# A change to a kernel

A Trainium2 kernel in Tile for eight cores. Each change is traced through the code before it is run; then its result is given, and at the end why.

## The inputs

From the reference program:

~~~python
kernel_name = 'mk_adaln_d1_jaxref_r2_a84835'
~~~

The reference program's inputs, by name, type and shape, before any split over the cores:

~~~text
L0_attn_x: bfloat16 [4, 2048, 512]
L0_attn_W_kv_down: bfloat16 [512, 128]
L0_attn_W_k_up: bfloat16 [128, 512]
L0_attn_W_v_up: bfloat16 [128, 512]
L0_attn_W_q: bfloat16 [512, 512]
L0_attn_W_q_rope: bfloat16 [512, 32]
L0_attn_W_k_rope: bfloat16 [128, 32]
L0_attn_W_o: bfloat16 [512, 512]
L0_ffn_W_r: bfloat16 [512, 512]
L0_ffn_W_k: bfloat16 [512, 512]
L0_ffn_W_v: bfloat16 [512, 512]
L0_ffn_mu_r: bfloat16 [512]
L0_ffn_mu_k: bfloat16 [512]
L0_c: bfloat16 [4, 512]
L0_wmod: bfloat16 [512, 3072]
~~~

## The kernel

This version passes the check below.

~~~python
import numpy as np
import concourse.bass as bass
from concourse import mybir
F32 = mybir.dt.float32
BF16 = mybir.dt.bfloat16
ACT = mybir.ActivationFunctionType
OP = mybir.AluOpType
T = 2048
D = 512
NH = 16
def input_shard_spec():
    return {
        "L0_attn_x": (("core_a", "core_b"), None, None),
        "L0_c": (("core_a", "core_b"), None),
    }
def _tables():
    inv = 1.0 / 10000.0 ** (np.arange(0, 32, 2, dtype=np.float32) / 32)
    fr = np.outer(np.arange(T, dtype=np.float32), inv.astype(np.float32)).astype(np.float32)
    cos, sin = np.cos(fr).T, np.sin(fr).T
    cs = np.concatenate([cos, cos, -sin, sin], axis=0).astype(np.float32)
    sel = np.zeros((2, 128, 2), np.float32)
    sel[0, :, 0] = 1.0
    sel[1, :, 1] = 1.0
    return np.ascontiguousarray(cs), sel
def kernel(tc, ins, outs):
    nc = tc.nc
    out = outs[0]
    x_d = ins["L0_attn_x"]
    cs_np, sel_np = _tables()
    cs_d = nc.inline_tensor(cs_np, name="rope_cs")
    sel_d = nc.inline_tensor(sel_np, name="half_sel")
    pid = nc.partition_id()
    half = pid % 2
    peer = pid + 1 - 2 * half
    offs = [512 * half, 512 * (3 - half), 512 * (1 - half), 1024 * (1 - half)]
    from contextlib import ExitStack
    with ExitStack() as st:
        E = st.enter_context
        cst = E(tc.tile_pool(name="cst", bufs=1))
        tmp = E(tc.tile_pool(name="tmp", bufs=2))
        ptp = E(tc.tile_pool(name="ptp", bufs=4))
        post = E(tc.tile_pool(name="post", bufs=1))
        ps_s = E(tc.tile_pool(name="ps_s", bufs=2, space=bass.MemoryType.PSUM))
        ps_a = E(tc.tile_pool(name="ps_a", bufs=1, space=bass.MemoryType.PSUM))
        ps_m = E(tc.tile_pool(name="ps_m", bufs=2, space=bass.MemoryType.PSUM))
        dr = E(tc.tile_pool(name="dr", bufs=1, space=bass.MemoryType.DRAM))
        cnt = [0]
        def mtile(shape, dt=F32):
            cnt[0] += 1
            return ps_m.tile(shape, dt, tag="m", name=f"m{cnt[0]}")
        x_own = cst.tile([128, 8, D], BF16, name="x_own")
        tabs = {}
        sel = cst.tile([128, 2], F32, name="sel")
        def xsrc(j):
            return x_d[0, bass.ds(offs[j], 512), :].rearrange("(t p) d -> p t d", p=128)
        nc.sync.dma_start(out=x_own[:, 0:4, :], in_=xsrc(0))
        cT = cst.tile([128, 4], BF16, name="cT")
        nc.scalar.dma_start(out=cT[:], in_=ins["L0_c"][:, :].rearrange("o (k p) -> p (o k)", p=128))
        wm_v = ins["L0_wmod"][:, :].rearrange("(k p) n -> p k n", p=128)
        def load_w(name, key, cols, eng):
            t = cst.tile([128, 4, cols], BF16, name=name)
            eng.dma_start(out=t[:], in_=ins[key][:, :].rearrange("(k p) n -> p k n", p=128))
            return t
        wms = {}
        def load_wm(n, eng):
            wms[n] = tmp.tile([128, 4, 512], BF16, tag="ld", name=f"wm{n}", bufs=4)
            eng.dma_start(out=wms[n][:], in_=wm_v[:, :, 512 * n:512 * (n + 1)])
        load_wm(0, nc.scalar)
        load_wm(1, nc.scalar)
        wkvd = load_w("wkvd", "L0_attn_W_kv_down", 128, nc.sync)
        wku = cst.tile([128, 512], BF16, name="wku")
        nc.sync.dma_start(out=wku[:], in_=ins["L0_attn_W_k_up"][:, :])
        wvu = cst.tile([128, 512], BF16, name="wvu")
        nc.sync.dma_start(out=wvu[:], in_=ins["L0_attn_W_v_up"][:, :])
        wkr = cst.tile([128, 64], BF16, name="wkr")
        nc.sync.dma_start(out=wkr[:, 0:32], in_=ins["L0_attn_W_k_rope"][:, :])
        wqr = cst.tile([128, 4, 64], BF16, name="wqr")
        nc.sync.dma_start(out=wqr[:, :, 0:32], in_=ins["L0_attn_W_q_rope"][:, :].rearrange("(k p) n -> p k n", p=128))
        wq = load_w("wq", "L0_attn_W_q", 512, nc.sync)
        nc.sync.dma_start(out=sel[:], in_=sel_d[bass.ds(half, 1), :, :].rearrange("o p n -> p (o n)"))
        def load_tab(j):
            tabs[j] = tmp.tile([64, 512], F32, tag="tab", name=f"tab{j}")
            nc.sync.dma_start(out=tabs[j][:], in_=cs_d[:, bass.ds(offs[j], 512)])
        load_tab(0)
        load_tab(1)
        nc.sync.dma_start(out=x_own[:, 4:8, :], in_=xsrc(1))
        xt = {0: x_own[:, 0:4, :], 1: x_own[:, 4:8, :]}
        wo = load_w("wo", "L0_attn_W_o", 512, nc.sync)
        muk = cst.tile([128, 4], BF16, name="muk")
        mur = cst.tile([128, 4], BF16, name="mur")
        nc.sync.dma_start(out=muk[:], in_=ins["L0_ffn_mu_k"][:].rearrange("(k p) -> p k", p=128))
        nc.sync.dma_start(out=mur[:], in_=ins["L0_ffn_mu_r"][:].rearrange("(k p) -> p k", p=128))
        ident = cst.tile([128, 128], BF16, name="ident")
        nc.gpsimd.memset(ident[:], 0.0)
        nc.gpsimd.affine_select(out=ident[:], in_=ident[:], compare_op=OP.not_equal, fill=1.0, base=0, pattern=[[-1, 128]], channel_multiplier=1)
        mhalf = cst.tile([128, 8], F32, name="mhalf")
        nc.gpsimd.memset(mhalf[:], -0.5)
        nc.vector.tensor_copy(wkr[:, 32:48], wkr[:, 16:32])
        nc.vector.tensor_copy(wkr[:, 48:64], wkr[:, 0:16])
        nc.vector.tensor_copy(wqr[:, :, 32:48], wqr[:, :, 16:32])
        nc.vector.tensor_copy(wqr[:, :, 48:64], wqr[:, :, 0:16])
        cth = cst.tile([128, 4], F32, name="cth")
        nc.scalar.activation(cth[:], cT[:], ACT.Tanh, scale=0.5)
        sT = cst.tile([128, 4], BF16, name="sT")
        ch = cst.tile([128, 4], F32, name="ch")
        nc.vector.tensor_scalar(ch[:], cT[:], 0.5, None, OP.mult)
        nc.vector.scalar_tensor_tensor(sT[:], cth[:], 1.0, ch[:], OP.add, OP.mult)
        sTb = cst.tile([128, 4, 128], BF16, name="sTb")
        nc.vector.tensor_copy(sTb[:], sT[:].unsqueeze(2).broadcast_to([128, 4, 128]))
        mods = cst.tile([128, 16], F32, name="mods")
        def colmods(n, dst0, plus):
            p = mtile([128, 4])
            for j in range(4):
                for k in range(4):
                    nc.tensor.matmul(p[:, j:j + 1], wms[n][:, k, 128 * j:128 * (j + 1)], sT[:, k:k + 1], start=(k == 0), stop=(k == 3))
            nc.vector.tensor_scalar(mods[:, dst0:dst0 + 4], p[:], plus, None, OP.add)
        colmods(0, 0, 0.0)
        colmods(1, 4, 1.0)
        gab = cst.tile([128, D], BF16, name="gab")
        gbb = cst.tile([128, D], BF16, name="gbb")
        wop = wo
        def gate_row(n, dst, k2):
            p = mtile([128, D])
            for k in range(4):
                nc.tensor.matmul(p[:], sTb[:, k, :], wms[n][:, k, :], start=(k == 0), stop=(k == 3))
            sg = post.tile([128, D], BF16, tag="d", name=f"sg{n}", bufs=2)
            nc.vector.tensor_scalar(sg[:], p[:], 0.0, 2.0, OP.is_ge, OP.mult)
            nc.vector.tensor_scalar(sg[:], sg[:], -1.0, None, OP.add)
            ab = post.tile([128, D], F32, tag="u", name=f"ab{n}")
            nc.vector.tensor_tensor(ab[:], p[:], sg[:], OP.mult)
            yield
            nc.vector.tensor_scalar(ab[:], ab[:], 0.25, k2, OP.max, OP.mult)
            nc.vector.tensor_tensor(dst[:], ab[:], sg[:], OP.mult)
            yield
        wT = {}
        def ffn_weight(name, key):
            nat = tmp.tile([128, 4, D], BF16, tag="ld", name=f"nat_{name}", bufs=4)
            nc.sync.dma_start(out=nat[:], in_=ins[key][:, :].rearrange("(k p) n -> p k n", p=128))
            t = cst.tile([128, 4, D], BF16, name=f"wT_{name}")
            wT[name] = t
            def step(c):
                def f():
                    p = mtile([128, 4, 128], BF16)
                    for k in range(4):
                        nc.tensor.transpose(p[:, k, :], nat[:, k, 128 * c:128 * (c + 1)], ident[:])
                    if name == "v":
                        nc.vector.tensor_tensor(t[:, c, :], p[:].rearrange("p a b -> p (a b)"), gbb[:], OP.mult)
                    else:
                        nc.vector.tensor_copy(t[:, c, :], p[:].rearrange("p a b -> p (a b)"))
                return f
            return [step(c) for c in range(4)]
        kp = cst.tile([128, 8, T], BF16, name="kp")
        qp = cst.tile([128, 8, 1024], BF16, name="qp")
        qf = qp
        vp = cst.tile([128, 16, NH, 33], BF16, name="vp")
        nc.gpsimd.memset(vp[:, :, :, 32:33], 1.0)
        ctx = [dict() for _ in range(4)]
        def evac(j, n, o, i):
            if j < 2 and n % 2 == 0:
                nc.scalar.copy(o, i)
            else:
                nc.vector.tensor_copy(o, i)
        def pro_h(j):
            x, cx = xt[j], ctx[j]
            mv = tmp.tile([128, 4, 2], F32, tag="mv", name=f"mv{j}")
            ve = tmp.tile([128, 4], F32, tag="ve", name=f"ve{j}")
            rs = tmp.tile([128, 4], F32, tag="rs", name=f"rs{j}")
            xn = tmp.tile([128, 4, D], BF16, tag="xn", name=f"xn{j}", bufs=1)
            for t in range(4):
                bs = tmp.tile([128, 6], F32, tag="bs", name=f"bs{j}_{t}")
                nc.vector.bn_stats(bs[:], x[:, t, :])
                nc.vector.bn_aggr(mv[:, t, :], bs[:])
                if t == 1 and j:
                    yield
            nc.vector.tensor_scalar(ve[:], mv[:, :, 1], 1e-5, None, OP.add)
            nc.gpsimd.tensor_tensor(rs[:], ve[:], mhalf[:, 0:4], OP.pow)
            yield
            for t in range(4):
                nc.vector.tensor_scalar(xn[:, t, :], x[:, t, :], mv[:, t, 0:1], rs[:, t:t + 1], OP.subtract, OP.mult)
            yield
            hT = tmp.tile([128, 4, 512], BF16, tag="hT", name=f"hT{j}")
            cx["hT"] = hT
            for c in range(4):
                p = mtile([128, 4, 128], BF16)
                for t in range(4):
                    nc.tensor.transpose(p[:, t, :], xn[:, t, 128 * c:128 * (c + 1)], ident[:])
                o = hT[:, c, :]
                i = p[:].rearrange("p a b -> p (a b)")
                if c % 2 == 0:
                    nc.scalar.activation(o, i, ACT.Identity, bias=mods[:, c:c + 1], scale=mods[:, 4 + c:5 + c])
                else:
                    nc.vector.tensor_scalar(o, i, mods[:, 4 + c:5 + c], mods[:, c:c + 1], OP.mult, OP.add)
                yield
            p = mtile([128, 512])
            for c in range(4):
                nc.tensor.matmul(p[:], wkvd[:, c, :], hT[:, c, :], start=(c == 0), stop=(c == 3))
            ck = tmp.tile([128, 512], BF16, tag="ck", name=f"ck{j}")
            nc.vector.tensor_copy(ck[:], p[:])
            cx["ck"] = ck
            yield
            incs[f"ck{j}"] = cc.remote_dma_broadcast_einops(gck[j], ck[:], remote_sem=cc.sems[10 + j], repeat="R p f -> S R p f")
        def pro_recv():
            for j in range(2):
                cc.wait_inc(cc.sems[10 + j], incs[f"ck{j}"], acquire=[gck[j]])
            for j, sl in ((3, 1 - half), (2, 0)):
                if j == 3:
                    load_tab(3)
                ck = tmp.tile([128, 512], BF16, tag="cko", name=f"ck{j}")
                src = gck_t[bass.ds(sl, 1), :, :, :] if j == 3 else gck_t[0:1, :, :, :]
                src = src.rearrange("a (b h) p f -> a b h p f", h=2)[:, bass.ds(pid // 2, 1), bass.ds(1 - half, 1)]
                nc.sync.dma_start(out=ck[:], in_=src.rearrange("a b h p f -> p (a b h f)"))
                ctx[j]["ck"] = ck
        def rope(which, j):
            cx, c0 = ctx[j], 512 * j
            p = mtile([128, 512])
            if which == "k":
                nc.tensor.matmul(p[0:64, :], wkr[:], cx["ck"][:], start=True, stop=True)
            else:
                for c in range(4):
                    nc.tensor.matmul(p[0:64, :], wqr[:, c, :], cx["hT"][:, c, :], start=(c == 0), stop=(c == 3))
            t1 = tmp.tile([32, 512], F32, tag="t1", name=f"t1{which}{j}", bufs=1)
            t2 = tmp.tile([32, 512], F32, tag="t2", name=f"t2{which}{j}", bufs=1)
            nc.vector.tensor_tensor(t1[:], p[0:32, :], tabs[j][0:32, :], OP.mult)
            nc.vector.tensor_tensor(t2[:], p[32:64, :], tabs[j][32:64, :], OP.mult)
            r = tmp.tile([32, 512], BF16, tag="rp", name=f"rp{which}{j}")
            nc.vector.tensor_tensor(r[:], t1[:], t2[:], OP.add)
            dst = kp if which == "k" else qp
            for a in (32, 96):
                nc.sync.dma_start(out=dst[a:a + 32, :, c0:c0 + 512], in_=r[:].unsqueeze(1).broadcast_to([32, 8, 512]))
        def up(which, j):
            cx, c0 = ctx[j], 512 * j
            u = tmp.tile([128, 4, 512], BF16, tag="up", name=f"up{which}{j}")
            for m in range(4):
                p = mtile([128, 512])
                if which == "k":
                    nc.tensor.matmul(p[:], wku[:, 128 * m:128 * (m + 1)], cx["ck"][:], start=True, stop=True)
                else:
                    for c in range(4):
                        nc.tensor.matmul(p[:], wq[:, c, 128 * m:128 * (m + 1)], cx["hT"][:, c, :], start=(c == 0), stop=(c == 3))
                evac(j, m, u[:, m, :], p[:])
                if m < 3:
                    yield
            dst = kp if which == "k" else qp
            for a in range(4):
                lo = 64 * (a % 2)
                nc.sync.dma_start(out=dst[lo:lo + 32, (a // 2)::2, c0:c0 + 512], in_=u[32 * a:32 * (a + 1), :, :])
            yield
        def pro_k(j):
            rope("k", j)
            yield
            yield from up("k", j)
        def pro_q(j):
            rope("q", j)
            yield
            yield from up("q", j)
        def pro_v(j):
            for t in range(4):
                p = mtile([128, 512])
                nc.tensor.matmul(p[:], ctx[j]["ck"][:, 128 * t:128 * (t + 1)], wvu[:], start=True, stop=True)
                evac(j, t, vp[:, 4 * j + t, :, 0:32], p[:].rearrange("p (h d) -> p h d", d=32))
                yield
        def s_qf(p):
            def f():
                t = tmp.tile([128, 512], BF16, tag="qft", name=f"qft{p}", bufs=1)
                nc.vector.tensor_scalar(t[:], qp[:, p, 512:1024], sel[:, 0:1], None, OP.mult)
                u = tmp.tile([128, 512], BF16, tag="qfu", name=f"qfu{p}", bufs=1)
                nc.vector.tensor_scalar(u[:], qp[:, p, 0:512], sel[:, 1:2], None, OP.mult)
                nc.vector.tensor_tensor(qf[:, p, 0:512], t[:], u[:], OP.add)
            return f
        olow = [cst.tile([128, NH, 33], F32, name=f"olow{i}") for i in range(4)]
        ohx = [cst.tile([128, NH, 33], F32, name=f"ohx{i}") for i in range(4)]
        def segment(kind, i, on_start=None, on_end=None):
            def setup():
                if on_start:
                    on_start()
                if kind == "L":
                    return qp[:, :, 128 * i:128 * (i + 1)]
                if kind == "F":
                    return qf[:, :, 128 * i:128 * (i + 1)]
                return qp[:, :, 512 + 128 * i:512 + 128 * (i + 1)]
            if kind == "L":
                kts, diag = [i] + list(range(i)), i
            elif kind == "F":
                kts, diag = [12, 13, 14, 15], -1
            else:
                kts, diag = [4 + i] + list(range(4, 4 + i)) + [0, 1, 2, 3, 8, 9, 10, 11], 4 + i
            blocks = [(p, kt) for p in range(8) for kt in kts]
            c = {"acc": None, "q": None}
            out_groups = []
            for g0 in range(0, len(blocks), 4):
                out_groups.append(group(kind, i, g0, blocks, diag, c, setup, on_end))
            return out_groups
        def group(kind, i, g0, blocks, diag, c, setup, on_end):
            grp = blocks[g0:g0 + 4]
            st = {}
            def score():
                if g0 == 0:
                    c["q"] = setup()
                q = c["q"]
                s = ps_s.tile([128, 2, 512], F32, tag="s", name=f"s{kind}{i}_{g0}")
                for b, (p, kt) in enumerate(grp):
                    for h in range(2):
                        nc.tensor.matmul(
                            s[:, h, 128 * b:128 * (b + 1)],
                            kp[64 * h:64 * (h + 1), p, 128 * kt:128 * (kt + 1)],
                            q[64 * h:64 * (h + 1), p, :],
                            start=True, stop=True,
                        )
                pt = ptp.tile([128, 2, 512], BF16, tag="pt", name=f"pt{kind}{i}_{g0}")
                nc.scalar.activation(pt[:], s[:], ACT.Exp, scale=0.125)
                for b, (p, kt) in enumerate(grp):
                    if kt == diag:
                        a = pt[:, :, 128 * b:128 * (b + 1)]
                        nc.gpsimd.affine_select(out=a, in_=a, compare_op=OP.is_ge, fill=0.0, base=0, pattern=[[0, 2], [1, 128]], channel_multiplier=-1)
                st["pt"] = pt
            def pv():
                pt = st["pt"]
                total = 4 * (len(blocks) // 8) * 2
                for b, (p, kt) in enumerate(grp):
                    n = g0 + b
                    part = p // 4
                    if n % (len(blocks) // 2) == 0:
                        c["acc"] = [ps_a.tile([128, 512], F32, tag=f"acc{r}", name=f"acc{kind}{i}_{part}_{r}") for r in range(2)]
                        c["n"] = 0
                    acc = c["acc"]
                    for h in range(2):
                        hd = 2 * p + h
                        for r in range(2):
                            nc.tensor.matmul(
                                acc[r][:, 33 * (hd - 8 * part):33 * (hd - 8 * part + 1)],
                                pt[64 * r:64 * (r + 1), h, 128 * b:128 * (b + 1)], vp[64 * r:64 * (r + 1), kt, hd, :],
                                start=(c["n"] == 0), stop=(c["n"] == total - 1), skip_group_check=True,
                            )
                        c["n"] += 1
                    if c["n"] == total:
                        finish_half(kind, i, part, acc)
                if g0 + 4 >= len(blocks) and on_end:
                    on_end()
            return score, pv
        def finish_half(kind, i, part, acc):
            a0, a1 = (acc[r][:, 0:264].rearrange("p (h d) -> p h d", d=33) for r in range(2))
            lo, hx = olow[i][:, 8 * part:8 * part + 8, :], ohx[i][:, 8 * part:8 * part + 8, :]
            if kind == "L":
                nc.vector.tensor_copy(lo, a0)
                nc.vector.tensor_tensor(lo, a1, lo, OP.add)
            elif kind == "F":
                nc.vector.tensor_copy(hx, a0)
                nc.vector.tensor_tensor(hx, a1, hx, OP.add)
                nc.vector.scalar_tensor_tensor(lo, hx, sel[:, 1:2], lo, OP.mult, OP.add)
            else:
                nc.vector.scalar_tensor_tensor(hx, hx, sel[:, 0:1], a0, OP.mult, OP.add)
                nc.vector.tensor_tensor(hx, a1, hx, OP.add)
        h2 = [cst.tile([128, 4, 513], BF16, name=f"h2_{s}") for s in range(2)]
        x2s = [x_own[:, r, :] for r in range(8)]
        def post_attn(hi, i):
            o = ohx[i] if hi else olow[i]
            r = 4 * hi + i
            c = {}
            rc = post.tile([128, NH, 1], F32, tag="rc", name=f"rc{r}")
            nc.vector.reciprocal(rc[:], o[:, :, 32:33])
            an = post.tile([128, NH, 32], BF16, tag="an", bufs=2, name=f"an{r}")
            nc.vector.tensor_tensor(an[:], o[:, :, 0:32], rc[:].broadcast_to([128, NH, 32]), OP.mult)
            yield
            p = mtile([128, 4, 128], BF16)
            anf = an[:].rearrange("p h d -> p (h d)")
            for k in range(4):
                nc.tensor.transpose(p[:, k, :], anf[:, 128 * k:128 * (k + 1)], ident[:])
            aT = post.tile([128, 4, 128], BF16, tag="aT", bufs=2, name=f"aT{r}")
            nc.vector.tensor_copy(aT[:], p[:])
            yield
            p = mtile([128, D])
            for k in range(4):
                nc.tensor.matmul(p[:], aT[:, k, :], wop[:, k, :], start=(k == 0), stop=(k == 3))
            x2 = x2s[r]
            nc.vector.tensor_tensor(x2, p[:], x2, OP.add)
            bs = post.tile([128, 6], F32, tag="bs2", bufs=2, name=f"bs2{r}")
            nc.vector.bn_stats(bs[:], x2)
            mv = post.tile([128, 2], F32, tag="mv2", bufs=3, name=f"mv2{r}")
            nc.vector.bn_aggr(mv[:], bs[:])
            ve = post.tile([128, 1], F32, tag="ve2", bufs=2, name=f"ve2{r}")
            nc.vector.tensor_scalar(ve[:], mv[:, 1:2], 1e-5, None, OP.add)
            rs = post.tile([128, 1], F32, tag="rs2", bufs=3, name=f"rs2{r}")
            nc.gpsimd.tensor_tensor(rs[:], ve[:], mhalf[:, 0:1], OP.pow)
            yield
            xn = post.tile([128, D], BF16, tag="xn2", bufs=2, name=f"xn2{r}")
            nc.vector.tensor_scalar(xn[:], x2, mv[:, 0:1], rs[:], OP.subtract, OP.mult)
            yield
            p = mtile([128, 4, 128], BF16)
            for k in range(4):
                nc.tensor.transpose(p[:, k, :], xn[:, 128 * k:128 * (k + 1)], ident[:])
            for k in range(4):
                nc.vector.tensor_scalar(h2[hi][:, k, 1 + 128 * i:1 + 128 * (i + 1)], p[:, k, :], mods[:, 12 + k:13 + k], mods[:, 8 + k:9 + k], OP.mult, OP.add)
            yield
        gath = [dr.tile([8, 128, D], BF16, name=f"gath{r}") for r in range(8)]
        def post_ffn(hi, i):
            r = 4 * hi + i
            c = {}
            cur = h2[hi][:, :, 1 + 128 * i:1 + 128 * (i + 1)]
            prv = h2[hi][:, :, 128 * i:128 * (i + 1)]
            d = post.tile([128, 4, 128], BF16, tag="d", bufs=2, name=f"d{r}")
            nc.gpsimd.tensor_tensor(d[:], cur, prv, OP.subtract)
            yield
            for nm, mu in (("k", muf[:, 0:4]), ("r", muf[:, 4:8])):
                xk = post.tile([128, 4, 128], BF16, tag="x" + nm, bufs=2, name=f"x{nm}{r}")
                for k in range(4):
                    nc.vector.scalar_tensor_tensor(xk[:, k, :], d[:, k, :], mu[:, k:k + 1], prv[:, k, :], OP.mult, OP.add)
                c[nm] = xk
                yield
            p = mtile([128, 4, 128])
            for m in range(4):
                for k in range(4):
                    nc.tensor.matmul(p[:, m, :], wT["k"][:, k, 128 * m:128 * (m + 1)], c["k"][:, k, :], start=(k == 0), stop=(k == 3))
            rl = post.tile([128, 4, 128], BF16, tag="rl", name=f"rl{r}")
            nc.vector.tensor_scalar(rl[:], p[:], 0.0, None, OP.max)
            ka = post.tile([128, 4, 128], BF16, tag="ka", bufs=2, name=f"ka{r}")
            nc.vector.tensor_tensor(ka[:], rl[:], rl[:], OP.mult)
            yield
            p = mtile([128, D])
            for k in range(4):
                nc.tensor.matmul(p[:], c["r"][:, k, :], wT["r"][:, k, :], start=(k == 0), stop=(k == 3))
            th = post.tile([128, D], BF16, tag="th", bufs=2, name=f"th{r}")
            nc.scalar.activation(th[:], p[:], ACT.Tanh, scale=0.5)
            yield
            p = mtile([128, D])
            for k in range(4):
                nc.tensor.matmul(p[:], ka[:, k, :], wT["v"][:, k, :], start=(k == 0), stop=(k == 3))
            u = post.tile([128, D], F32, tag="u", name=f"u{r}")
            nc.vector.scalar_tensor_tensor(u[:], th[:], 1.0, p[:], OP.add, OP.mult)
            ob = post.tile([128, D], BF16, tag="ob", name=f"ob{r}", bufs=3)
            nc.vector.tensor_tensor(ob[:], u[:], x2s[r], OP.add)
            yield
            send(r, ob)
        gck_t = dr.tile([2, 8, 128, 512], BF16, name="gck")
        gck = [gck_t[0], gck_t[1]]
        halo_l = cst.tile([128, 8, 4], BF16, name="halo_l")
        halo_h = cst.tile([128, 8, 4], BF16, name="halo_h")
        cc = E(tc.collective(replica_groups=[list(range(8))], shared_outs=[g[:] for g in gath] + [halo_l[:], halo_h[:], gck_t[:]], sems=12))
        incs = {}
        def send(r, ob):
            incs[r] = cc.remote_dma_broadcast_einops(gath[r][:], ob[:], remote_sem=cc.sems[r], repeat="R p f -> S R p f")
        def store(hi, i):
            def f():
                r = 4 * hi + i
                cc.wait_inc(cc.sems[r], incs[r], acquire=[gath[r][:]])
                g = gath[r][:].rearrange("(b h) p f -> h b p f", h=2)
                for hf in range(2):
                    t0 = (512 * (3 - hf) if hi else 512 * hf) + 128 * i
                    nc.sync.dma_start(out=out[:, t0:t0 + 128, :], in_=g[hf])
            return f
        muf = cst.tile([128, 8], F32, name="muf")
        nc.vector.tensor_copy(muf[:, 0:4], muk[:])
        nc.vector.tensor_copy(muf[:, 4:8], mur[:])
        def run(*gens):
            for g in gens:
                for _ in g:
                    pass
        run(pro_h(0), pro_k(0), pro_q(0), pro_v(0))
        for n in (2, 3, 4, 5):
            load_wm(n, nc.sync)
        def g_mods():
            yield from gate_row(2, gab, 1.0)
            for k in range(4):
                nc.vector.tensor_tensor(wo[:, k, :], wo[:, k, :], gab[:], OP.mult)
                if k % 2:
                    yield
            colmods(3, 8, 0.0)
            yield
            colmods(4, 12, 1.0)
            yield
            yield from gate_row(5, gbb, 0.5)
        hsem = {}
        def halo_send(hi):
            def f():
                hs = post.tile([128, 4], BF16, tag="hs", name=f"hs{hi}")
                nc.vector.tensor_copy(hs[:].unsqueeze(2), h2[hi][:, :, 512:513])
                with_halo[hi] = cc2.remote_dma_broadcast_einops(
                    (halo_l, halo_h)[hi][:], hs[:], remote_sem=cc2.sems[8 + hi], repeat="R p c -> S p R c")
            return f
        def halo_recv(hi):
            def f():
                hb = (halo_l, halo_h)[hi]
                cc2.wait_inc(cc2.sems[8 + hi], with_halo[hi], acquire=[hb[:]])
                pr = post.tile([128, 4], BF16, tag="pr", name=f"pr{hi}")
                nc.sync.dma_start(out=pr[:], in_=hb[:].rearrange("p (b h) c -> p b h c", h=2)[:, bass.ds(pid // 2, 1), bass.ds(1 - half, 1), :].rearrange("p b h c -> p (b h c)"))
                col = h2[hi][:, :, 0:1]
                if hi == 0:
                    nc.vector.tensor_scalar(col, pr[:].unsqueeze(2), sel[:, 1:2], None, OP.mult)
                else:
                    t = post.tile([128, 4, 1], F32, tag="prt", name="prt")
                    nc.vector.tensor_scalar(t[:], pr[:].unsqueeze(2), sel[:, 0:1], None, OP.mult)
                    nc.vector.scalar_tensor_tensor(col, h2[0][:, :, 512:513], sel[:, 1:2], t[:], OP.mult, OP.add)
            return f
        with_halo = {}
        cc2 = cc
        active, waiting = [], []
        WIDTH = [2]
        def add(*gens):
            waiting.extend(gens)
        def seq(*parts):
            for p in parts:
                if callable(p):
                    p()
                    yield
                elif isinstance(p, int):
                    for _ in range(p):
                        yield
                else:
                    yield from p
        def stage():
            while len(active) < WIDTH[0] and waiting:
                active.append(waiting.pop(0))
            while active:
                g = active.pop(0)
                try:
                    next(g)
                except StopIteration:
                    if waiting:
                        active.append(waiting.pop(0))
                    continue
                active.append(g)
                return True
            return False
        def drain():
            while stage():
                pass
        def steps(fs):
            for f in fs:
                f()
                yield
        def ffn_w(name, key):
            yield from steps(ffn_weight(name, key))
        def f_start():
            drain()
            for p in range(8):
                s_qf(p)()
            load_tab(2)
            add(up("k", 1), pro_v(1), pro_k(2), pro_v(2))
            add(g_mods())
            for nm, key in (("k", "L0_ffn_W_k"), ("r", "L0_ffn_W_r"), ("v", "L0_ffn_W_v")):
                add(ffn_w(nm, key))
        def low_done():
            add(seq(post_attn(0, 3), halo_send(0), 2), post_attn(0, 0), post_attn(0, 1), seq(post_attn(0, 2), halo_recv(0)))
            add(post_ffn(0, 1), post_ffn(0, 2), post_ffn(0, 0), post_ffn(0, 3))
        def h3_done():
            add(seq(post_attn(1, 3), halo_send(1), 2), seq(store(0, 1), store(0, 2)))
        def h0_done():
            add(seq(post_attn(1, 0), halo_recv(1), store(0, 0), store(0, 3), post_ffn(1, 0)))
        def h1_done():
            add(seq(post_attn(1, 1), post_ffn(1, 1), store(1, 0)))
        groups = []
        for i in (3, 0, 1, 2):
            groups += segment("L", i)
        for i in (3, 0, 1, 2):
            groups += segment("F", i, on_start=f_start if i == 3 else None, on_end=low_done if i == 2 else None)
        hend = {3: h3_done, 0: h0_done, 1: h1_done}
        for i in (3, 0, 1, 2):
            groups += segment("H", i, on_start=drain if i == 3 else None, on_end=hend.get(i))
        add(pro_h(1))
        add(seq(10, lambda: rope("k", 1), pro_q(1)))
        add(seq(pro_recv, 2, pro_k(3), pro_v(3)))
        DEPTH = 2
        E(tc.manual_schedule(engines={mybir.EngineType.PE, mybir.EngineType.Activation, mybir.EngineType.DVE, mybir.EngineType.Pool, mybir.EngineType.SP}))
        credit = 0.0
        for n, (score, pv) in enumerate(groups):
            score()
            credit += 2 if n < 20 else 1.5
            while credit >= 1:
                stage()
                credit -= 1
            if n >= DEPTH:
                groups[n - DEPTH][1]()
        for n in range(len(groups) - DEPTH, len(groups)):
            groups[n][1]()
        add(post_attn(1, 2))
        drain()
        add(post_ffn(1, 2), post_ffn(1, 3))
        drain()
        for i in range(1, 4):
            store(1, i)()
~~~

## The check

Each version is built for the chip and then run in the instruction-level simulator with its race detector on. The run must end, and the outputs must be finite and agree with the reference within bounds. A version can fail by a data race, a semaphore race, a deadlock, NaN or inf, wrong values, a read of memory that it has not written, or a refusal by the build. The simulator fills memory that was never written with NaN and refuses most reads of bytes that still belong to an earlier tile. Tile gives a tile its slot at its first write; tiles of one tag take their slots in the order in which the code first writes them, while other ready work may be reordered; a deadlock over slots is found when the kernel is built. The race detector takes semaphore waits and drains, with what follows from them, as order. Queue order serves between TensorE's matmuls and transposes, except in the row-tile case below; on another engine it does not order a compute instruction's write after an earlier compute instruction's read, whatever the distance. It also counts as data races, when nothing orders them, two engines on one PSUM bank and 32-partition quadrant, reads included; two matmuls from different row tiles of one tiling mode into one bank and quadrant; and two Pool instructions in which different Q7 cores both read or both write the same 16 partitions, the cores being counted from each operand's start partition. A wait on an engine's compute instruction covers its earlier compute instructions. Most reads of SBUF or PSUM bytes last written under another tensor's name are refused, padding included.

## Change 1, to the kernel above

~~~diff
--- before.py
+++ after.py
@@ -114,6 +114,11 @@
                 for k in range(4):
                     nc.tensor.matmul(p[:, j:j + 1], wms[n][:, k, 128 * j:128 * (j + 1)], sT[:, k:k + 1], start=(k == 0), stop=(k == 3))
             nc.vector.tensor_scalar(mods[:, dst0:dst0 + 4], p[:], plus, None, OP.add)
+        wz = ptp.tile([128, 512], BF16, tag="pt", name="wz")
+        nc.vector.memset(wz[:], 0.0)
+        wp = mtile([128, 512])
+        for _ in range(20):
+            nc.tensor.matmul(wp[:], wz[:, 0:128], wz[:], start=True, stop=True)
         colmods(0, 0, 0.0)
         colmods(1, 4, 1.0)
         gab = cst.tile([128, D], BF16, name="gab")
@@ -154,6 +159,12 @@
         qf = qp
         vp = cst.tile([128, 16, NH, 33], BF16, name="vp")
         nc.gpsimd.memset(vp[:, :, :, 32:33], 1.0)
+        done = set()
+        def need(*tags):
+            while not all(t in done for t in tags):
+                yield "W"
+        def mark(tag):
+            done.add(tag)
         ctx = [dict() for _ in range(4)]
         def evac(j, n, o, i):
             if j < 2 and n % 2 == 0:
@@ -197,7 +208,9 @@
             ck = tmp.tile([128, 512], BF16, tag="ck", name=f"ck{j}")
             nc.vector.tensor_copy(ck[:], p[:])
             cx["ck"] = ck
-            yield
+            mark(("ck", j))
+            yield
+            mark(("cks", j))
             incs[f"ck{j}"] = cc.remote_dma_broadcast_einops(gck[j], ck[:], remote_sem=cc.sems[10 + j], repeat="R p f -> S R p f")
         def pro_recv():
             for j in range(2):
@@ -352,14 +365,14 @@
                 nc.vector.tensor_tensor(hx, a1, hx, OP.add)
         h2 = [cst.tile([128, 4, 513], BF16, name=f"h2_{s}") for s in range(2)]
         x2s = [x_own[:, r, :] for r in range(8)]
-        def post_attn(hi, i):
+        def post_attn(hi, i, tail=False):
             o = ohx[i] if hi else olow[i]
             r = 4 * hi + i
             c = {}
             rc = post.tile([128, NH, 1], F32, tag="rc", name=f"rc{r}")
             nc.vector.reciprocal(rc[:], o[:, :, 32:33])
             an = post.tile([128, NH, 32], BF16, tag="an", bufs=2, name=f"an{r}")
-            nc.vector.tensor_tensor(an[:], o[:, :, 0:32], rc[:].broadcast_to([128, NH, 32]), OP.mult)
+            (nc.vector if tail else nc.gpsimd).tensor_tensor(an[:], o[:, :, 0:32], rc[:].broadcast_to([128, NH, 32]), OP.mult)
             yield
             p = mtile([128, 4, 128], BF16)
             anf = an[:].rearrange("p h d -> p (h d)")
@@ -390,6 +403,7 @@
                 nc.tensor.transpose(p[:, k, :], xn[:, 128 * k:128 * (k + 1)], ident[:])
             for k in range(4):
                 nc.vector.tensor_scalar(h2[hi][:, k, 1 + 128 * i:1 + 128 * (i + 1)], p[:, k, :], mods[:, 12 + k:13 + k], mods[:, 8 + k:9 + k], OP.mult, OP.add)
+            mark(("a", hi, i))
             yield
         gath = [dr.tile([8, 128, D], BF16, name=f"gath{r}") for r in range(8)]
         def post_ffn(hi, i):
@@ -397,6 +411,7 @@
             c = {}
             cur = h2[hi][:, :, 1 + 128 * i:1 + 128 * (i + 1)]
             prv = h2[hi][:, :, 128 * i:128 * (i + 1)]
+            yield from need(("a", hi, i), ("a", hi, i - 1) if i else ("halo", hi))
             d = post.tile([128, 4, 128], BF16, tag="d", bufs=2, name=f"d{r}")
             nc.gpsimd.tensor_tensor(d[:], cur, prv, OP.subtract)
             yield
@@ -410,14 +425,16 @@
             for m in range(4):
                 for k in range(4):
                     nc.tensor.matmul(p[:, m, :], wT["k"][:, k, 128 * m:128 * (m + 1)], c["k"][:, k, :], start=(k == 0), stop=(k == 3))
+            yield
             rl = post.tile([128, 4, 128], BF16, tag="rl", name=f"rl{r}")
-            nc.vector.tensor_scalar(rl[:], p[:], 0.0, None, OP.max)
+            nc.scalar.activation(rl[:], p[:], ACT.Relu)
             ka = post.tile([128, 4, 128], BF16, tag="ka", bufs=2, name=f"ka{r}")
             nc.vector.tensor_tensor(ka[:], rl[:], rl[:], OP.mult)
             yield
             p = mtile([128, D])
             for k in range(4):
                 nc.tensor.matmul(p[:], c["r"][:, k, :], wT["r"][:, k, :], start=(k == 0), stop=(k == 3))
+            yield
             th = post.tile([128, D], BF16, tag="th", bufs=2, name=f"th{r}")
             nc.scalar.activation(th[:], p[:], ACT.Tanh, scale=0.5)
             yield
@@ -430,6 +447,7 @@
             nc.vector.tensor_tensor(ob[:], u[:], x2s[r], OP.add)
             yield
             send(r, ob)
+            mark(("s", r))
         gck_t = dr.tile([2, 8, 128, 512], BF16, name="gck")
         gck = [gck_t[0], gck_t[1]]
         halo_l = cst.tile([128, 8, 4], BF16, name="halo_l")
@@ -469,31 +487,37 @@
             yield
             yield from gate_row(5, gbb, 0.5)
         hsem = {}
-        def halo_send(hi):
-            def f():
-                hs = post.tile([128, 4], BF16, tag="hs", name=f"hs{hi}")
-                nc.vector.tensor_copy(hs[:].unsqueeze(2), h2[hi][:, :, 512:513])
-                with_halo[hi] = cc2.remote_dma_broadcast_einops(
-                    (halo_l, halo_h)[hi][:], hs[:], remote_sem=cc2.sems[8 + hi], repeat="R p c -> S p R c")
-            return f
-        def halo_recv(hi):
-            def f():
-                hb = (halo_l, halo_h)[hi]
-                cc2.wait_inc(cc2.sems[8 + hi], with_halo[hi], acquire=[hb[:]])
-                pr = post.tile([128, 4], BF16, tag="pr", name=f"pr{hi}")
-                nc.sync.dma_start(out=pr[:], in_=hb[:].rearrange("p (b h) c -> p b h c", h=2)[:, bass.ds(pid // 2, 1), bass.ds(1 - half, 1), :].rearrange("p b h c -> p (b h c)"))
-                col = h2[hi][:, :, 0:1]
-                if hi == 0:
-                    nc.vector.tensor_scalar(col, pr[:].unsqueeze(2), sel[:, 1:2], None, OP.mult)
-                else:
-                    t = post.tile([128, 4, 1], F32, tag="prt", name="prt")
-                    nc.vector.tensor_scalar(t[:], pr[:].unsqueeze(2), sel[:, 0:1], None, OP.mult)
-                    nc.vector.scalar_tensor_tensor(col, h2[0][:, :, 512:513], sel[:, 1:2], t[:], OP.mult, OP.add)
-            return f
-        with_halo = {}
-        cc2 = cc
+        def halo(hi):
+            yield from need(("a", hi, 3))
+            hs = post.tile([128, 4], BF16, tag="hs", name=f"hs{hi}")
+            nc.vector.tensor_copy(hs[:].unsqueeze(2), h2[hi][:, :, 512:513])
+            yield
+            hb = (halo_l, halo_h)[hi]
+            n = cc.remote_dma_broadcast_einops(hb[:], hs[:], remote_sem=cc.sems[8 + hi], repeat="R p c -> S p R c")
+            for _ in range(8):
+                yield
+            cc.wait_inc(cc.sems[8 + hi], n, acquire=[hb[:]])
+            pr = post.tile([128, 4], BF16, tag="pr", name=f"pr{hi}")
+            nc.sync.dma_start(out=pr[:], in_=hb[:].rearrange("p (b h) c -> p b h c", h=2)[:, bass.ds(pid // 2, 1), bass.ds(1 - half, 1), :].rearrange("p b h c -> p (b h c)"))
+            for _ in range(5):
+                yield
+            col = h2[hi][:, :, 0:1]
+            if hi == 0:
+                nc.vector.tensor_scalar(col, pr[:].unsqueeze(2), sel[:, 1:2], None, OP.mult)
+            else:
+                t = post.tile([128, 4, 1], F32, tag="prt", name="prt")
+                nc.vector.tensor_scalar(t[:], pr[:].unsqueeze(2), sel[:, 0:1], None, OP.mult)
+                nc.vector.scalar_tensor_tensor(col, h2[0][:, :, 512:513], sel[:, 1:2], t[:], OP.mult, OP.add)
+            mark(("halo", hi))
+            yield
+        def stores(hi, i):
+            yield from need(("s", 4 * hi + i))
+            for _ in range(10):
+                yield
+            store(hi, i)()
+            yield
         active, waiting = [], []
-        WIDTH = [2]
+        WIDTH = [4]
         def add(*gens):
             waiting.extend(gens)
         def seq(*parts):
@@ -507,22 +531,24 @@
                 else:
                     yield from p
         def stage():
-            while len(active) < WIDTH[0] and waiting:
-                active.append(waiting.pop(0))
-            while active:
+            for _ in range(64):
+                while len(active) < WIDTH[0] and waiting:
+                    active.append(waiting.pop(0))
+                if not active:
+                    return False
                 g = active.pop(0)
                 try:
-                    next(g)
+                    r = next(g)
                 except StopIteration:
-                    if waiting:
-                        active.append(waiting.pop(0))
                     continue
                 active.append(g)
-                return True
+                if r != "W":
+                    return True
             return False
         def drain():
             while stage():
                 pass
+            assert not active and not waiting
         def steps(fs):
             for f in fs:
                 f()
@@ -539,14 +565,15 @@
             for nm, key in (("k", "L0_ffn_W_k"), ("r", "L0_ffn_W_r"), ("v", "L0_ffn_W_v")):
                 add(ffn_w(nm, key))
         def low_done():
-            add(seq(post_attn(0, 3), halo_send(0), 2), post_attn(0, 0), post_attn(0, 1), seq(post_attn(0, 2), halo_recv(0)))
+            add(post_attn(0, 3), post_attn(0, 0), halo(0), post_attn(0, 1), post_attn(0, 2))
             add(post_ffn(0, 1), post_ffn(0, 2), post_ffn(0, 0), post_ffn(0, 3))
+            add(*[stores(0, i) for i in (1, 2, 0, 3)])
         def h3_done():
-            add(seq(post_attn(1, 3), halo_send(1), 2), seq(store(0, 1), store(0, 2)))
+            add(post_attn(1, 3), halo(1))
         def h0_done():
-            add(seq(post_attn(1, 0), halo_recv(1), store(0, 0), store(0, 3), post_ffn(1, 0)))
+            add(post_attn(1, 0), post_ffn(1, 0), stores(1, 0))
         def h1_done():
-            add(seq(post_attn(1, 1), post_ffn(1, 1), store(1, 0)))
+            add(post_attn(1, 1), post_ffn(1, 1), stores(1, 1))
         groups = []
         for i in (3, 0, 1, 2):
             groups += segment("L", i)
@@ -556,14 +583,14 @@
         for i in (3, 0, 1, 2):
             groups += segment("H", i, on_start=drain if i == 3 else None, on_end=hend.get(i))
         add(pro_h(1))
-        add(seq(10, lambda: rope("k", 1), pro_q(1)))
-        add(seq(pro_recv, 2, pro_k(3), pro_v(3)))
+        add(seq(need(("ck", 1)), lambda: rope("k", 1), pro_q(1)))
+        add(seq(need(("cks", 1)), 6, pro_recv, 2, pro_k(3), pro_v(3)))
         DEPTH = 2
         E(tc.manual_schedule(engines={mybir.EngineType.PE, mybir.EngineType.Activation, mybir.EngineType.DVE, mybir.EngineType.Pool, mybir.EngineType.SP}))
         credit = 0.0
         for n, (score, pv) in enumerate(groups):
             score()
-            credit += 2 if n < 20 else 1.5
+            credit += 2 if n < 20 or n >= 52 else 1.5
             while credit >= 1:
                 stage()
                 credit -= 1
@@ -571,9 +598,9 @@
                 groups[n - DEPTH][1]()
         for n in range(len(groups) - DEPTH, len(groups)):
             groups[n][1]()
-        add(post_attn(1, 2))
+        add(post_attn(1, 2, True))
         drain()
         add(post_ffn(1, 2), post_ffn(1, 3))
         drain()
-        for i in range(1, 4):
+        for i in range(2, 4):
             store(1, i)()
~~~

### Trace

1. Hunks in order.
 - `wz` (tag "pt", 4 slots), `wp` (PSUM tag "m", 2 slots) and 20 matmuls before `colmods(0, ...)`.
 - `done`, `need`, `mark`: trace-time Python only.
 - `pro_h`: marks "ck" and "cks" around its last yield.
 - `post_attn`: `an` moves to Pool unless `tail`; mark ("a", hi, i).
 - `post_ffn`: waits through `need`; two new yields hold a tag "m" tile; `rl` moves to ScalarE Relu; mark ("s", r).
 - `halo_send`/`halo_recv` are replaced by `halo`, with sems 8 and 9 as before; `stores` is added.
 - `WIDTH` goes from 2 to 4; `stage` is rewritten; `drain` asserts.
 - `low_done` and the `h*_done` callbacks re-queue work; prologue gating uses `need`; credit is 2 for n >= 52; the final store loop starts at 2.

2. Warm-up. `nc.vector.memset(wz[:], 0.0)` writes all 512 columns before the 20 matmuls read `wz[:, 0:128]` and `wz[:]`. The output is 512 fp32, which is one bank, and the Trainium skill's PSUM page allows exactly that per matmul. `wp` is never read, so its slot is free after the last matmul. The later "pt" tiles come four per rotation, and `wz` has no reader beyond PE. Closed.

3. `pro_h` marks and `pro_recv`. `mark(("cks", j))` precedes the broadcast, but no yield lies between them, so `incs["ck1"]` exists before any other generator runs. `need(("cks", 1))` then gates `pro_recv`, which waits on sems 10 and 11. Both increments have been issued in the code by then. Closed.

4. `an` on Pool: both inputs and the output are SBUF, so the rule that Pool cannot touch PSUM is kept. `o` and `rc` are written by DVE and tracked by Tile. Relu on ScalarE reads PSUM and writes bf16 to SBUF, which is legal. Closed.

5. `WIDTH` and shared tags, first trips. From the `E(tc.manual_schedule(...))` line, PE, DVE, ACT, Pool and SP follow code order. At n = 20 `f_start` calls `drain()`, so both lists are empty. It then queues `up("k", 1)` (U), `pro_v(1)` (V1), `pro_k(2)` (K2), `pro_v(2)` (V2), `g_mods` (G), and the three `ffn_w` generators (FK, FR, FV).
 Yields: U has 3 + 1 = 4, V1 has 4, K2 has 1 + 4 = 5, V2 has 4. Four rounds of U, V1, K2, V2 run. Tag "up" has 2 slots, and only U and K2 hold one. Each `mtile` here is evacuated in its own step, so nothing on "m" is held. No trouble in these rounds.

6. Round five by hand. U stops, and the refill gives [V1, K2, V2, G]. V1 stops: [K2, V2, G, FK]. K2 takes its fifth step: [V2, G, FK, K2]. V2 stops: [G, FK, K2, FR]. G takes step 1: [FK, K2, FR, G]. FK takes step 1: [K2, FR, G, FK]. K2 stops: [FR, G, FK, FV]. FR takes step 1 next, while G has taken only one step.

7. Question: does `nat_r` have a slot then? Tag "ld" has `bufs=4`. The writes so far, in code order, are wm0, wm1, wm2, wm3, wm4, wm5, nat_k. wm0 and wm1 were read by `colmods(0, ...)` and `colmods(1, ...)` long before, so wm4 and wm5 use their two slots. wm2 and wm3 hold the other two. G's steps are:
 - step 1: `gate_row(2, ...)`, matmuls on wm2
 - step 2: the rest of that gate's DVE work
 - steps 3 and 4: scaling of `wo`
 - step 5: `colmods(3, 8, 0.0)`, reading wm3
 - step 6: `colmods(4, 12, 1.0)`, reading wm4
 - step 7: `gate_row(5, ...)`, reading wm5

 FK's nat_k takes wm2's slot, whose readers are in G's step 1, already traced. For nat_r the four slots hold nat_k, wm3, wm4 and wm5. nat_k still has three transposing steps to come, and the other three have their only readers in G's steps 5, 6 and 7. No slot is free, and none can become free from instructions already in the code.

8. Does this only delay nat_r, or close a cycle? FR's first step runs `nc.sync.dma_start(out=nat[:], ...)` and, in the same step, `nc.tensor.transpose(p[:, k, :], nat[:, k, 128 * c:128 * (c + 1)], ident[:])`. Those transposes wait on the DMA. The DMA waits for a slot, released at the earliest by nat_k's last transposes (FK step 4) or by G's step 5. Both are PE instructions placed after FR's transposes in PE order, which the manual schedule holds. PE waits for SP's DMA, and the DMA waits for a later PE instruction. This is a cycle on the "ld" slots.

9. Could the old width have had the same trouble? With two active, K2 and V2 were followed by G and FK, running G1 FK1 G2 FK2 G3 FK3 G4 FK4 G5, then FK stopped and FR entered. The next steps were G6, then FR1. By then wm3 had been read in G5 and nat_k in FK4, so nat_r found a slot. FV entered after FR3, once G had stopped, and wm4 and wm5 had been read. The width of 2 kept that order; 4 breaks it. Can credit change it? `stage()` order depends only on the two lists, and no other `add` occurs until `low_done`, two groups into H, so the finding stands. The drain at n = 52 cannot reorder steps either.

10. Remaining places, briefly. `post_ffn` now holds an "m" tile over two yields with up to four generators active, and `d` has 2 slots, so further slot cycles there are possible; they come later in the code and were not followed. `halo` writes `hs` before its broadcast and waits on sem 8 + hi with its own `n`, so no semaphore is shared wrongly. `prv` at i = 0 reads column 0 only after `mark(("halo", hi))`, traced after its write. The store for r = 5 is now in `h1_done`, so dropping it from the final loop loses nothing. The `drain` assertion holds at n = 20 and n = 52, as every `need` tag is marked by a queued generator.

11. Ranking. The "ld" cycle at FR's first step follows from the printed queue order and does not depend on timing. Slot deadlocks are found when the kernel is built, before any value or race can be seen. The possible cycles of step 10 would show the same way. The forecast is a deadlock over the slots of tag "ld", with nat_r waiting for wm3 while PE waits for nat_r.

Verdict before the run: it deadlocks (chance of passing: 4 in 100).

### Result

The version deadlocked.

~~~text
concourse.bass_interp.DeadlockException: Deadlock detected!
Tile nat_r_1644 (needed by I-1645, InstDMACopy from kernel.py::143) is waiting for a slot of tag 'ld' of pool 'tmp' (bufs=4); all of that tag's slots are held by nat_k_1608, wm3_407, wm4_409, wm5_411.
If the tiles on a line above must be live at the same time, raise bufs= for their tag or give some of them another tag.
Core 0, ins I-1648, InstMatmult from kernel.py::150 deadlocked waiting for instruction I-1645, InstDMACopy from kernel.py::143 to complete in instruction I-1648
Core 0, ins I-1649, InstMatmult from kernel.py::150 deadlocked waiting for instruction I-1645, InstDMACopy from kernel.py::143 to complete in instruction I-1649
Core 0, ins I-1649, InstMatmult from kernel.py::150 deadlocked waiting for instruction I-1648, InstMatmult from kernel.py::150 to start in instruction I-1649
Core 0, ins I-1650, InstMatmult from kernel.py::150 deadlocked waiting for instruction I-1649, InstMatmult from kernel.py::150 to start in instruction I-1650
Core 0, ins I-1651, InstMatmult from kernel.py::150 deadlocked waiting for instruction I-1648, InstMatmult from /opt
~~~

## Trying a fix

Steps 7 and 8 found it: nat_r_1644 lacks an "ld" slot beside nat_k_1608, wm3_407, wm4_409 and wm5_411, so I-1645 stalls I-1648. FV would likewise read gbb before gate_row(5) is traced. A repair must trace all of g_mods before any ffn_w step.

~~~diff
--- before.py
+++ after.py
@@ -487,4 +487,5 @@
             yield
             yield from gate_row(5, gbb, 0.5)
+            mark("mods")
         hsem = {}
         def halo(hi):
@@ -555,4 +556,5 @@
                 yield
         def ffn_w(name, key):
+            yield from need("mods")
             yield from steps(ffn_weight(name, key))
         def f_start():
~~~

After the mark every wm reader is traced, so the three nat tiles fit the four slots, and gbb is written before FV reads it. g_mods stands ahead of its waiters, so drain terminates. No space is added. The hidden risk is width 4 later: three post_attn share two-slot tags an, aT and xn2, but the releasing PE steps follow closely; by hand count post_ffn never needs a third held "m" tile. Chance of passing: 82 in 100.

The patched version passed the check.

The run confirms that the patched version builds and passes; no chip ran it. The patch cures the fault for the check but adds more order than needed, giving up the overlap of `g_mods` with the "k" and "r" `ffn_w` steps. "A repair must trace all of g_mods before any ffn_w step" is false: `nat_k` needs only `gate_row(2, gab, 1.0)` traced, and `nat_r` only `colmods(3, 8, 0.0)`. The `gbb` fault was not tested alone.

## Why change 1 failed

The deciding rule comes from the check's description: a tile takes its slot at its first write, in code order. A slot whose last reader is still to come on PE cannot serve a load that an earlier PE instruction awaits. The old width of 2 protected these lines. The trace does not mention `gbb`: the VectorE evacuation in the "v" steps multiplies by it, so its writer has to be traced first.

On a chip. The build stops while the instructions are being ordered, so no program exists and nothing reaches a chip.

The trace in hindsight. Steps 6 to 8 decided it: the hand-run rounds put the first step of the "r" generator after only one step of `g_mods`, and step 7's list of holders matches the message. Step 9 holds as well: G has 8 yields (2, 2, 1, 1, 2), so after G6 and FR1 come G7, FR2, G8, FR3, and G's stop follows FR3, as stated. Step 10's possible further cycles over `d` and "m" are settled for the check by the patched version, which keeps those lines and passes.

To carry over. When a trace-time scheduler's width changes under a manual engine order, replay the generators by hand and list, for each shared tag, which slots have had their last reader issued before the next tile's first write. A last reader issued later is a fault only if it, or something it waits for, needs the new tile or its slot, or stands in a held queue behind an instruction that does.
